# A change to a kernel

A Trainium2 kernel in raw Bass. Each change is traced through the code before it is run; then its result is given, and at the end why.

## The inputs

From the reference program:

~~~python
kernel_name = 'mk_gnn_ffn_d1_gnn_r32_15f210'
~~~

The reference program's inputs, by name, type and shape:

~~~text
x: float32 [256, 768]
src: int32 [8192]
dst: int32 [8192]
L0_gnn_W1: float32 [768, 6144]
L0_gnn_a_src1: float32 [8, 768]
L0_gnn_a_dst1: float32 [8, 768]
L0_gnn_b1: float32 [6144]
L0_gnn_W2: float32 [6144, 768]
L0_gnn_a_src2: float32 [1, 768]
L0_gnn_a_dst2: float32 [1, 768]
L0_gnn_b2: float32 [768]
L0_ffn_attn_q: float32 [4, 768, 768]
L0_ffn_attn_k: float32 [4, 768, 768]
L0_ffn_attn_v: float32 [4, 768, 768]
L0_ffn_attn_o: float32 [4, 768, 768]
L0_ffn_ffn_wi: float32 [4, 768, 96]
L0_ffn_ffn_wo: float32 [4, 96, 768]
L0_ffn_ln1: float32 [4, 768]
L0_ffn_ln2: float32 [4, 768]
L0_ffn_ln_f: float32 [768]
L0_ffn_rel_emb: float32 [32, 12]
L0_ffn_gate_w: float32 [2, 768, 8]
L0_ffn_moe_w1: float32 [2, 8, 768, 96]
L0_ffn_moe_w2: float32 [2, 8, 96, 768]
~~~

## The kernel

This version passes the check below. Parts that the changes do not touch are left out, as marked.

~~~python
from contextlib import ExitStack, contextmanager
import numpy as np
import concourse.bass as bass
from concourse import mybir
F32 = mybir.dt.float32
F32R = mybir.dt.float32r
BF16 = mybir.dt.bfloat16
I32 = mybir.dt.int32
ALU = mybir.AluOpType
ACT = mybir.ActivationFunctionType
AX = mybir.AxisListType.X
P = 128
N = 256
NB = N // P
D = 768
KC = D // P
HALF = D // 2
SLAB = KC * HALF
E = 8192
EC = E // P
GH = 8
L = 4
H = 12
DK = 64
F = 96
NE = 8
NBUCKET = 32
RING = 4
# ... lines 29 to 35 stand in the diff
BIG = 3e38
# ... lines 37 to 44 stand in the diff
        self.eng, self.sem, self.base, self.n = eng, sem, 0, 0
# ... lines 46 to 50 left out
    def loop(self, start, end, per):
        first = self.base + self.n
        with self.eng.Fori(start, end) as it:
            self.base, self.n = it * per + (first - start * per), 0
# ... lines 55 to 61 stand in the diff
            return ctx.enter_context(nc.sbuf_tensor(name, shape, dt))
        def sem(name):
            return ctx.enter_context(nc.semaphore(name))
        raw = sb("raw", [P, RING, SLAB])
        w_hi = sb("w_hi", [P, RING, SLAB], F32R)
        w_lo = sb("w_lo", [P, RING, SLAB], F32R)
        act_hi = sb("act_hi", [P, KC, N], F32R)
        act_lo = sb("act_lo", [P, KC, N], F32R)
# ... lines 70 to 73 left out
        ident = sb("ident", [P, P])
# ... lines 75 to 78 left out
        mv = sb("mv", [P, NB, 2])
# ... lines 80 to 88 stand in the diff
            def gsb(name, shape, dt=F32):
# ... lines 90 to 119 left out
        qT = sb("qT", [P, KC, N])
# ... lines 121 to 132 left out
        gel = qT[:, 0:2, :]
        hidc = qT[:, 2:4, :]
# ... lines 135 to 140 stand in the diff
        tied = sb("tied", [P, NB, NE, NE])
        rank = sb("rank", [P, NB, NE])
        gexp = sb("gexp", [P, NB, NE])
        gden = sb("gden", [P, NB])
        cw = sb("cw", [P, NB, NE])
        bank = [ctx.enter_context(nc.psum_tensor(f"bank{b}", [P, 512], F32)) for b in range(8)]
        dist_dram = nc.dram_tensor("dist_dram", (P, H, REL), F32, kind="Internal").ap()
        x_loaded = sem("x_loaded")
        small_loaded = sem("small_loaded")
        idx_loaded = sem("idx_loaded")
        raw_loaded = [sem(f"raw_loaded{r}") for r in range(RING)]
# ... lines 152 to 155 left out
        pool_const = sem("pool_const")
# ... lines 157 to 163 stand in the diff
        sq_ready = sem("sq_ready")
# ... lines 165 to 167 left out
        rms_row_ready = sem("rms_row_ready")
# ... lines 169 to 209 left out
        o_part = sem("o_part")
# ... lines 211 to 218 stand in the diff
        cw_ready = sem("cw_ready")
# ... lines 220 to 227 left out
        out_part = sem("out_part")
        final_ready = sem("final_ready")
        dve_step = sem("dve_step")
        xv = x.rearrange("(b p) d -> p b d", p=P)
# ... lines 232 to 238 stand in the diff
        def halves(b):
            return bank[b][:, :].rearrange("p (c n) -> p c n", c=2)
        def turned(c):
# ... lines 242 to 247 stand in the diff
        @block.sync
        def _(sp):
            sp.dma_start(res[:, :, :], xv).then_inc(x_loaded, 16)
            sp.dma_start(ident[:, :], ident_in).then_inc(x_loaded, 16)
            for r in range(RING):
# ... lines 253 to 264 stand in the diff
                load_pos(0, pos)
            with sp.Fori(0, L // 2) as it:
                for pos in range(AHEAD, PAIR_SLABS + AHEAD):
                    load_pos(it, pos)
            sp.wait_ge(final_ready, 2)
            sp.dma_start(ov, final[:, :, :]).then_inc(out_stored, 16)
            sp.wait_ge(out_stored, 16)
        @block.gpsimd
        def _(pool):
            pool.dma_start(idx_i[:, 0, :], src.rearrange("(p c) -> p c", p=P)).then_inc(idx_loaded, 16)
            pool.dma_start(idx_i[:, 1, :], dst.rearrange("(p c) -> p c", p=P)).then_inc(idx_loaded, 16)
# ... lines 276 to 279 left out
            def power(n):
                pool.wait_ge(rs_ready, n)
                nc.gpsimd.tensor_tensor(rs_out[:, :], rs_in[:, :], minus_half[:, :], ALU.pow)\
# ... lines 283 to 288 stand in the diff
            pool.dma_start(dist_dram.rearrange("p h r -> h p r"),
                           dist[:, :].unsqueeze(1).to_broadcast([H, P, REL])).then_inc(dist_stored, 16)
# ... lines 291 to 296 stand in the diff
            pool.wait_ge(agg2_full, 4)
            pool.wait_ge(dist_stored, 16)
            skew = bass.AP(tensor=dist_dram.tensor, offset=dist_dram.offset + P - 1,
# ... lines 300 to 310 stand in the diff
            act.dma_start(earlier[:, :, :], earlier_in.partition_broadcast(P)).then_inc(small_loaded, 16)
            def split(k, r, rows=P, n=SLAB, first=False):
                act.wait_ge(raw_loaded[r], 16 * (k + 1))
                if not first:
                    act.wait_ge(slab_used, k * 4 + (r - 3))
                nc.scalar.activation(w_hi[0:rows, r, 0:n], raw[0:rows, r, 0:n], ACT.Copy)\
                    .then_inc(hi_ready, 1)
            def split_pos(it, pos):
                split(it * (PAIR_SLABS // 4) + (GNN_SLABS // 4 + pos // 4), pos % 4, *slab_shape(pos))
# ... lines 320 to 327 left out
            def h_copy(i, g, slab, buf, b):
                half, tok = divmod(g, 2)
                if tok == 0:
                    act.wait_ge(h_part, i * 2 + (half + 1))
                else:
                    act.wait_ge(slab_used, slab + (half + 1))
                nc.scalar.activation(h_nat[:, buf, tok, cols(half)], bank[b][:, 0:HALF], ACT.Copy)\
                    .then_inc(h_ready, 1)
            def row_spread(i):
                act.wait_ge(alpha_ready, i + 1)
                nc.scalar.activation(srcrow[:, :, :],
                                     alpha[:, 0, :].unsqueeze(2).to_broadcast([P, NB, P]),
                                     ACT.Copy).then_inc(row_ready, 1)
# ... lines 341 to 345 left out
            def graph_pT(i):
                act.wait_ge(gpT_full, i + 1)
                nc.scalar.activation(gpT[:, :, :], halves(7), ACT.Copy).then_inc(gpT_ready, 1)
            def elu_bias(i, p):
# ... lines 350 to 352 left out
                for c in range(2):
                    col = i * KC + (2 * p + c)
                    nc.scalar.activation(elu_y[:, p % 2, c, :], halves(6 + p % 2)[:, c, :], ACT.Identity,
                                         bias=b1_sb[:, bass.ds(col, 1)]).then_inc(y_ready, 1)
# ... lines 357 to 373 left out
            def squares(m, g):
                half, tok = divmod(g, 2)
                act.wait_ge(res_ready, (m - 1) * 4 + (g + 1))
# ... lines 377 to 385 stand in the diff
                if row is not None:
                    act.wait_ge(rstd_ready, m + 2)
                    nc.scalar.activation(spread[:, :, :], rs_out[:, :].unsqueeze(2).to_broadcast([P, NB, P]),
                                         ACT.Copy).then_inc(spread_ready, 1)
                    act.wait_ge(row2_full, row)
                    nc.scalar.activation(rms_row[:, :], bank[3][:, 0:N], ACT.Copy).then_inc(rms_row_ready, 1)
# ... lines 392 to 400 left out
            nc.scalar.activation(dist[:, :], bank[0][0:H, 0:REL], ACT.Copy).then_inc(dist_ready, 1)
# ... lines 402 to 407 left out
            for b in range(NB):
                nc.scalar.activation(count[:, b, :], bank[2 + b][:, 0:N], ACT.Copy).then_inc(count_ready, 1)
# ... lines 410 to 447 left out
            def scores_exp(ly, hd):
                b = hd % PB
                act.wait_ge(max_ready, ly * H + (hd + 1))
# ... lines 451 to 454 left out
            def probT_copy(ly, hd):
                act.wait_ge(pT_full, ly * H + (hd + 1))
                if hd >= 2:
                    act.wait_ge(ctx_full, ly * (H // 2) + hd // 2)
                nc.scalar.activation(probT[:, hd % 2], halves(4 + hd % 2), ACT.Copy).then_inc(pT_ready, 1)
            def context_high(ly, j):
                act.wait_ge(ctx_full, ly * (H // 2) + (j + 1))
                nc.scalar.activation(hid_hi[:, j, :], bank[6 + j % 2][:, 0:N], ACT.Copy)\
                    .then_inc(ctx_hi_ready, 1)
            with act.Fori(0, L // 2) as it:
                for par in range(2):
                    ly = it * 2 + par
                    p0 = FIRST_POS[par]
# ... lines 468 to 471 left out
                    for g in range(4):
                        half, tok = divmod(g, 2)
                        if tok == 0:
                            act.wait_ge(v_part, ly * 2 + (half + 1))
                        else:
                            act.wait_ge(slab_used, pair_slab(it, p0 + 4 + half + 1))
                        nc.scalar.activation(v_nat[:, tok, cols(half)], bank[4 + g][:, 0:HALF], ACT.Copy,
# ... lines 479 to 487 stand in the diff
                        probT_copy(ly, hd)
                        if hd + 2 < H:
# ... lines 490 to 496 left out
                    norm_end(m + 1, ln2(ly), it * 3 + 3 if par == 1 else None)
                    if par == 0:
                        act.wait_ge(slab_used, pair_slab(it, WI_POS[0] + 1))
                        nc.scalar.activation(hid_hi[0:F, KC, :], bank[2][0:F, 0:N], ACT.Relu)\
                            .then_inc(base_hi_ready, 1)
# ... lines 502 to 507 stand in the diff
                    split_pos(it, p0 + 11)
# ... lines 509 to 511 left out
                    for b in range(NB):
                        nc.scalar.activation(cwx[:, b, :].rearrange("p (e f) -> p e f", e=NE),
                                             cw[:, b, :].unsqueeze(2).to_broadcast([P, NE, F]),
                                             ACT.Copy).then_inc(cwx_ready, 1)
# ... lines 516 to 521 left out
                    def expert_high(f):
                        act.wait_ge(weighted_ready, it * KC + (f + 1))
                        nc.scalar.activation(hid_hi[:, f, :], hidc[:, f % 2, :], ACT.Copy)\
                            .then_inc(m_hi_ready, 1)
# ... lines 526 to 537 stand in the diff
            squares(2 * L + 1, 3)
        @block.vector
        def _(dve):
# ... lines 541 to 543 left out
            def split(s, r, rows=P, n=SLAB):
# ... lines 545 to 551 stand in the diff
                for c in range(3 * half, 3 * half + 3):
                    dve.wait_ge(act_hi_ready, m * KC + (3 * half + (3 if c % 3 == 2 else 2)))
                    high = act_hi[:, c, :].bitcast(F32)
                    if weight is None:
                        ins = nc.vector.tensor_tensor(act_lo[:, c, :], turned(c), high, ALU.subtract)
# ... lines 557 to 564 left out
            def layernorm(t, to, n, done):
# ... lines 566 to 574 left out
                for g in range(4):
                    half, b = divmod(g, 2)
                    nc.vector.tensor_scalar(to[:, b, cols(half)], t[:, b, cols(half)], mv[:, b, 0:1],
                                            rs_out[:, b:b + 1], ALU.subtract, ALU.mult).then_inc(done, 1)
# ... lines 579 to 664 left out
            split(3, 3)
            for half in range(2):
                alphas(0, 0, half)
            split(4, 0)
            dve.wait_ge(count_ready, 2)
# ... lines 670 to 676 stand in the diff
            graph_norm(0)
            for half in range(2):
                alphas(1, 1, half)
            split(5, 1)
            with own.loop(0, (GH - 2) // 2, 2 * (2 + 2 + 3)) as it:
                for u in range(2):
                    i = it * 2 + u
                    elu_all(i)
# ... lines 685 to 691 stand in the diff
                    split(i * 4 + 9, 1)
# ... lines 693 to 699 stand in the diff
            for half in range(2):
                alphas(GH, 0, half)
            graph_max(GH)
            split_pos(0, 1)
            graph_norm(GH)
            for g in range(4):
                half, tok = divmod(g, 2)
# ... lines 707 to 715 left out
            def scores_max(ly, hd):
                b = hd % PB
                dve.wait_ge(s_full, ly * H + (hd + 1))
                dve.wait_ge(bias_loaded, 32)
                if hd >= PB:
                    dve.wait_ge(pT_full, ly * H + (hd - PB + 1))
# ... lines 722 to 729 left out
            def scores_norm(ly, hd):
                b = hd % PB
                dve.wait_ge(exp_ready, ly * (2 * H) + (2 * hd + 2))
# ... lines 733 to 737 left out
            def context_low(ly, j):
                dve.wait_ge(ctx_hi_ready, ly * (H // 2) + (j + 1))
# ... lines 740 to 746 stand in the diff
                    t = res[:, tok, cols(half)]
                    if scale:
                        ins = nc.vector.scalar_tensor_tensor(t, bank[g][:, 0:HALF], rs_out[:, tok:tok + 1], t,
                                                             ALU.mult, ALU.add)
# ... lines 751 to 758 stand in the diff
            def gate_weights(it):
                dve.wait_ge(logit_full, it + 1)
                for b in range(NB):
                    ins = nc.vector.tensor_scalar(lg[:, b, :], bank[6][:, b * NE:(b + 1) * NE],
# ... lines 763 to 775 left out
                nc.vector.tensor_tensor(lg[:, :, :], lg[:, :, :],
                                        lmax[:, :].unsqueeze(2).to_broadcast([P, NB, NE]),
                                        ALU.subtract).then_inc(lmax_ready, 1)
# ... lines 779 to 788 left out
            dense = 1 + H + 1
            with own.loop(0, L // 2, 2 * dense + 11) as it:
                for par in range(2):
                    ly = it * 2 + par
# ... lines 793 to 803 stand in the diff
                                dve.wait_ge(slab_used, pair_slab(it, p0 + half + 1))
                            n = 3 * half + c
                            t = qT if n < 6 else kT
# ... lines 807 to 818 stand in the diff
                        scores_norm(ly, hd)
                        if hd + 3 < H:
# ... lines 821 to 823 left out
                    context_low(ly, H // 2 - 1)
                    split_pos(it, p0 + 8)
# ... lines 826 to 833 stand in the diff
                        dve.wait_ge(base_hi_ready, ly + 1)
# ... lines 835 to 841 stand in the diff
                        continue
                    dve.wait_ge(slab_used, pair_slab(it, WI_POS[1] + 1))
                    dve.wait_ge(rms_row_ready, it * 3 + 3)
                    nc.vector.scalar_tensor_tensor(base[0:F, :], bank[2][0:F, 0:N], 0.0, rms_row[0:F, :],
# ... lines 846 to 850 left out
                    def expert_scaled(f):
                        if f % 3 < 2:
                            dve.wait_ge(m_part, it * 4 + (f // 3 * 2 + f % 3 + 1))
                        else:
                            dve.wait_ge(slab_used, pair_slab(it, W1_POS + f // 3 + 1))
# ... lines 856 to 858 left out
                                                ALU.mult).then_inc(scaled_ready, 1)
# ... lines 860 to 866 stand in the diff
                        if f >= 2:
# ... lines 868 to 870 left out
                            .then_inc(weighted_ready, 1)
# ... lines 872 to 889 stand in the diff
                                                        lnf_sb[:, :], ALU.mult, ALU.mult))
# ... lines 891 to 893 left out
        def _(pe):
            def split3(to, a_hi, a_lo, b_hi, b_lo, start, stop):
                nc.tensor.matmul(to, a_hi, b_hi, start=start, stop=False)
                nc.tensor.matmul(to, a_hi, b_lo, start=False, stop=False)
                return nc.tensor.matmul(to, a_lo, b_hi, start=False, stop=stop)
            def part(t, r, c, a, b, width=HALF):
                return t[:, r, c * width + a:c * width + b]
            def by_tokens(g, r, a_hi, a_lo, to, start=True, stop=True, ready=None):
                tok = slice(g % 2 * P, (g % 2 + 1) * P)
# ... lines 903 to 909 left out
            def by_features(to, r, a, b, width=HALF, ready=None, chunks=range(KC)):
                for c in chunks:
                    if ready is not None:
                        ready(c)
                    last = split3(to, part(w_hi, r, c, a, b, width), part(w_lo, r, c, a, b, width),
                                  act_hi[:, c, :], act_lo[:, c, :], c == 0, c == KC - 1)
                return last
            def turn_half(m, half, t):
                for c in range(3 * half, 3 * half + 3):
                    for b in range(NB):
                        last = nc.tensor.transpose(turned(c)[:, b * P:(b + 1) * P],
                                                   t[:, b, c * P:(c + 1) * P], ident[:, :])
                last.then_inc(nxT_full, 1)
# ... lines 923 to 933 stand in the diff
                    last.then_inc(slab_used if tok else h_part, 1)
                    if g == 0 and after_first is not None:
                        after_first()
            def source_row(i, wait_y=True):
                pe.wait_ge(row_ready, i + 1)
                if not (isinstance(i, int) and i == 0) and wait_y:
                    pe.wait_ge(y_ready, i * 6 - 2)
                for b in range(NB):
                    last = nc.tensor.transpose(bank[7][:, b * P:(b + 1) * P], srcrow[:, b, :], ident[:, :])
                last.then_inc(row_full, 1)
            def turn_weights(i):
                pe.wait_ge(gp_ready, i + 1)
                for s in range(NB):
                    for d in range(NB):
                        last = nc.tensor.transpose(halves(7)[:, s, d * P:(d + 1) * P],
                                                   e_sb[:, d, s * P:(s + 1) * P], ident[:, :])
                last.then_inc(gpT_full, 1)
            def aggregate(i, buf):
                pe.wait_ge(gpT_ready, i + 1)
                for p in range(3):
                    if p == 2:
                        pe.wait_ge(y_ready, i * 6 + 2)
                    for c in range(2):
                        for s in range(NB):
                            last = nc.tensor.matmul(halves(6 + p % 2)[:, c, :],
# ... lines 959 to 969 stand in the diff
                    if tok:
                        last.then_inc(slab_used, 1)
                    elif last_head:
                        last.then_inc(h_part, 1)
                    if g == 1 and between is not None:
                        between()
# ... lines 976 to 979 left out
            pe.wait_ge(x_loaded, 32)
# ... lines 981 to 991 stand in the diff
                    for k in range(4):
# ... lines 993 to 996 left out
                    last.then_inc(onehot_used, 1)
# ... lines 998 to 1004 stand in the diff
                nc.tensor.matmul(bank[b][:, 0:HALF], zeros[:, 0:P], zeros[:, 0:HALF], start=True, stop=False)
            turn_weights(0)
            with pe.Fori(0, (GH - 2) // 2) as it:
# ... lines 1008 to 1020 stand in the diff
# ... lines 1021 to 1026 left out
            def scores(ly, j):
                for b in range(2):
                    hd = 2 * j + b
                    rows = slice(b * DK, (b + 1) * DK)
                    if hd >= 4:
                        pe.wait_ge(max_ready, ly * H + (hd - 3))
                    for qb in range(NB):
                        last = nc.tensor.matmul(halves(2 * (j % 2) + b)[:, qb, :],
                                                qT[rows, j, qb * P:(qb + 1) * P], kT[rows, j, :],
                                                start=True, stop=True)
                    last.then_inc(s_full, 1)
            def turn_probs(ly, hd):
                pe.wait_ge(p_ready, ly * H + (hd + 1))
                if hd >= 2:
                    pe.wait_ge(pT_ready, ly * H + (hd - 1))
# ... lines 1042 to 1046 left out
            def context(ly, j):
                if j >= 2:
                    pe.wait_ge(ctx_lo_ready, ly * (H // 2) + (j - 1))
                for b in range(2):
                    hd = 2 * j + b
                    pe.wait_ge(pT_ready, ly * H + (hd + 1))
# ... lines 1053 to 1063 left out
            with pe.Fori(0, L // 2) as it:
                for par in range(2):
                    ly = it * 2 + par
# ... lines 1067 to 1074 stand in the diff
                    for n in (1, 2):
                        by_features(bank[n][:, 0:N], r, n * P, (n + 1) * P, chunks=early)
                    for n in range(3):
                        last = by_features(bank[n][:, 0:N], r, n * P, (n + 1) * P, chunks=late,
                                           ready=low(m) if n == 0 else None)
                        last.then_inc(slab_used if n == 2 else qk_part, 1)
                        if n == 0:
                            row_of_rms(it * 3 + (par + 1))
# ... lines 1083 to 1089 stand in the diff
                            pe.wait_ge(qk_ready, ly * 12 + (n - 3))
                        last = by_features(bank[n % 4][:, 0:N], (p0 + half) % RING, c * P, (c + 1) * P)
                        last.then_inc(slab_used if c == 2 else qk_part, 1)
# ... lines 1093 to 1099 stand in the diff
                    scores(ly, 0)
# ... lines 1101 to 1149 stand in the diff
                            last = by_features(bank[f % 4][:, 0:N], (W1_POS + half) % RING, c * P, (c + 1) * P,
                                               chunks=late if f < 2 else range(KC))
                            last.then_inc(slab_used if c == 2 else m_part, 1)
                            if f == 3:
                                pe.wait_ge(cwx_ready, it * 2 + 2)
                                for k in range(KC):
                                    for b in range(NB):
                                        last = nc.tensor.transpose(
                                            halves(4 + k // 2)[:, k % 2, b * P:(b + 1) * P],
                                            cwx[:, b, k * P:(k + 1) * P], ident[:, :])
# ... lines 1160 to 1166 stand in the diff
                    for g in range(4):
                        half, tok = divmod(g, 2)
                        ts = slice(tok * P, (tok + 1) * P)
                        to = bank[g][:, 0:HALF]
                        if g == 3:
                            turn_tokens(m + 2, 0)
                        last = split3(to, hid_hi[0:F, KC, ts], hid_lo[0:F, KC, ts], w_hi[0:F, wo, cols(half)],
                                      w_lo[0:F, wo, cols(half)], True, par == 0)
                        if par == 1:
                            ready = (lambda k: pe.wait_ge(m_lo_ready, it * KC + (k + 1))) if g == 0 else None
                            last = by_tokens(g, (W2_POS + half) % RING, hid_hi, hid_lo, to, start=False,
                                             ready=ready)
                        if tok == 0:
                            last.then_inc(out_part, 1)
                        elif par == 1:
                            last.then_inc(slab_used, 1 + half)
                        else:
                            last.then_inc(slab_used if half else out_part, 1)
def kernel(x, src, dst, **w):
# ... lines 1186 to 1190 left out
    def g(name):
        return np.asarray(w[name])
    slabs = np.zeros((SLABS, P, SLAB), np.float32)
    at = 0
    def put(t):
        nonlocal at
        slabs[at:at + len(t), :t.shape[1], :t.shape[2]] = t
        at += len(t)
    W1, W2 = g("L0_gnn_W1"), g("L0_gnn_W2")
    put(columns(W1[:, :D]))
    put(columns(W1[:, D:2 * D]))
    for i in range(GH):
        if i + 2 < GH:
            put(columns(W1[:, (i + 2) * D:(i + 3) * D]))
        put(columns(W2[i * D:(i + 1) * D]))
# ... lines 1206 to 1212 stand in the diff
            put(columns(g("L0_ffn_moe_w2")[m].reshape(NE * F, D)))
        put(g("L0_ffn_ffn_wo")[ly][None])
    far = np.abs(np.arange(-(N - 1), N))
    starts = list(range(1, 8)) + [int(np.ceil(8 * 2 ** (k / 2))) for k in range(8)]
    bucket = sum((far >= s).astype(np.int64) for s in starts) + 16 * (np.arange(-(N - 1), N) > 0)
    buckets = (np.arange(NBUCKET)[:, None] == bucket[None]).astype(np.float32)
    arrays = {
        "x": np.asarray(x), "src": np.asarray(src), "dst": np.asarray(dst), "slabs": slabs,
        "avec": np.stack([g("L0_gnn_a_src1"), g("L0_gnn_a_dst1")], axis=1),
        "a2": np.concatenate([g("L0_gnn_a_src2"), g("L0_gnn_a_dst2")]),
        "b1c": g("L0_gnn_b1").reshape(GH * KC, P).T,
        "b2": g("L0_gnn_b2"),
# ... lines 1225 to 1231 stand in the diff
        "buckets": buckets,
        "earlier": np.tril(np.ones((NE, NE), np.float32), -1),
# ... lines 1234 to 1244 left out
~~~

## The check

Each version is built for the chip and then run in the instruction-level simulator with its race detector on. The run must end, and the outputs must be finite and agree with the reference within bounds. A version can fail by a data race, a semaphore race, a deadlock, NaN or inf, wrong values, a read of memory that it has not written, or a refusal by the build. The simulator fills memory that was never written with NaN and refuses most reads of bytes that still belong to an earlier tile. The race detector takes semaphore waits and drains, with what follows from them, as order. Queue order serves between TensorE's matmuls and transposes, except in the row-tile case below; on another engine it does not order a compute instruction's write after an earlier compute instruction's read, whatever the distance. It also counts as data races, when nothing orders them, two engines on one PSUM bank and 32-partition quadrant, reads included; two matmuls from different row tiles of one tiling mode into one bank and quadrant; and two Pool instructions in which different Q7 cores both read or both write the same 16 partitions, the cores being counted from each operand's start partition. A wait on an engine's compute instruction covers its earlier compute instructions. Most reads of SBUF or PSUM bytes last written under another tensor's name are refused, padding included.

## Change 1, to the kernel above

~~~diff
--- before.py
+++ after.py
@@ -29,7 +29,6 @@
 GNN_SLABS = 4 * GH
 PAIR_SLABS = 24
 SLABS = GNN_SLABS + L // 2 * PAIR_SLABS + 2
-WI_COLS = KC * F
 REL = 2 * N - 1
 BW = REL - P + 1
 MASKED = -1e30
@@ -37,8 +36,10 @@
 FIRST_POS = (0, 10)
 WI_POS = (8, 18)
 WO_POS = (9, 23)
+WI_WIDTH = (F, F + NE)
 W1_POS, W2_POS = 19, 21
 AHEAD = 2
+POOL_SPLITS = ((7, 10, 11), (17, 20, 21, 22, 24, 25))
 PB = 4
 class Chain:
     def __init__(self, eng, sem):
@@ -55,7 +56,7 @@
             yield it
             assert self.n == per, (self.n, per)
         self.base, self.n = first + (end - start) * per, 0
-def build(nc, x, src, dst, slabs, avec, a2, b1c, b2, ln1c, ln2c, lnf, gate, rel, ident_in,
+def build(nc, x, src, dst, slabs, avec, a2, b1c, b2, ln1c, ln2c, lnf, rel, ident_in,
           iota_in, buckets_in, earlier_in, out):
     with ExitStack() as ctx:
         def sb(name, shape, dt=F32):
@@ -80,9 +81,6 @@
         b1_sb = sb("b1_sb", [P, GH * KC])
         ln1_sb = sb("ln1_sb", [P, (L + 1) * KC])
         ln2_sb = sb("ln2_sb", [P, L * KC])
-        gate_sb = sb("gate_sb", [P, L // 2 * KC * NE])
-        gate_hi = sb("gate_hi", [P, KC * NE], F32R)
-        gate_lo = sb("gate_lo", [P, KC * NE], F32R)
         earlier = sb("earlier", [P, NE, NE])
         holds = sb("holds", [P, H + 1])
         with ExitStack() as gctx:
@@ -135,6 +133,7 @@
         base = qT[:, 4, :]
         scaled = kT[:, 0:2, :]
         cwx = v_nat
+        logitT = qT[:, 5, :]
         lg = sb("lg", [P, NB, NE])
         lmax = sb("lmax", [P, NB])
         above = sb("above", [P, NB, NE, NE])
@@ -157,7 +156,7 @@
         rs_ready = sem("rs_ready")
         rstd_ready = sem("rstd_ready")
         hi_ready = sem("hi_ready")
-        lo_ready = sem("lo_ready")
+        lo_ready = [sem(f"lo_ready{r}") for r in range(RING)]
         slab_used = sem("slab_used")
         nx_ready = sem("nx_ready")
         res_ready = sem("res_ready")
@@ -211,8 +210,7 @@
         base_ready = sem("base_ready")
         base_hi_ready = sem("base_hi_ready")
         base_lo_ready = sem("base_lo_ready")
-        gate_hi_ready = sem("gate_hi_ready")
-        gate_lo_ready = sem("gate_lo_ready")
+        logitT_ready = sem("logitT_ready")
         logit_full = sem("logit_full")
         lmax_ready = sem("lmax_ready")
         gexp2_ready = sem("gexp2_ready")
@@ -232,7 +230,7 @@
         ov = out.rearrange("(b p) d -> p b d", p=P)
         def slab_shape(pos):
             if pos in WI_POS:
-                return P, KC * F
+                return P, KC * WI_WIDTH[WI_POS.index(pos)]
             if pos in WO_POS:
                 return F, D
             return P, SLAB
@@ -242,6 +240,8 @@
             return halves(4 + 2 * (c // 3) + c % 3 // 2)[:, c % 3 % 2, :]
         def cols(half):
             return slice(half * HALF, (half + 1) * HALF)
+        def pair_round(it, pos):
+            return it * (PAIR_SLABS // RING) + (GNN_SLABS // RING + pos // RING + 1)
         def pair_slab(it, pos):
             return it * PAIR_SLABS + (GNN_SLABS + pos)
         block = ctx.enter_context(nc.Block())
@@ -253,12 +253,12 @@
                 sp.dma_start(raw[:, r, :], slabs[r]).then_inc(raw_loaded[r], 16)
             with sp.Fori(1, GH) as k:
                 for r in range(RING):
-                    sp.wait_ge(lo_ready, k * 4 + (r - 3))
+                    sp.wait_ge(lo_ready[r], k)
                     sp.dma_start(raw[:, r, :], slabs[k * 4 + r]).then_inc(raw_loaded[r], 16)
             def load_pos(it, pos):
                 rows, n = slab_shape(pos)
                 r = pos % RING
-                sp.wait_ge(lo_ready, pair_slab(it, pos - 3))
+                sp.wait_ge(lo_ready[r], pair_round(it, pos) - 1)
                 sp.dma_start(raw[0:rows, r, 0:n], slabs[pair_slab(it, pos), 0:rows, 0:n])\
                     .then_inc(raw_loaded[r], 16)
             for pos in range(AHEAD):
@@ -283,6 +283,13 @@
                     .then_inc(rstd_ready, 1)
             def head_vectors(i, source):
                 pool.dma_start(av[:, :, :], source.partition_broadcast(P)).then_inc(av_loaded, 16)
+            def split(k, r, hi, rows=P, n=SLAB):
+                pool.wait_ge(hi_ready, hi)
+                nc.gpsimd.tensor_tensor(w_lo[0:rows, r, 0:n], raw[0:rows, r, 0:n],
+                                        w_hi[0:rows, r, 0:n].bitcast(F32), ALU.subtract)\
+                    .then_inc(lo_ready[r], 1)
+            def split_pos(it, pos):
+                split(pair_round(it, pos), pos % RING, pair_slab(it, pos + 1), *slab_shape(pos))
             power(1)
             head_vectors(0, avec[0])
             pool.wait_ge(dist_ready, 1)
@@ -291,6 +298,7 @@
             with pool.Fori(1, GH) as i:
                 pool.wait_ge(alpha_ready, i)
                 head_vectors(i, avec[i])
+                split(i + 1, 3, i * 4 + 4)
             pool.wait_ge(alpha_ready, GH)
             head_vectors(GH, a2)
             power(2)
@@ -300,11 +308,21 @@
                            ap=[[H * REL - 1, P], [REL, H], [1, BW]])
             pool.dma_start(bias[:, :, :], skew).then_inc(bias_loaded, 16)
             pool.dma_start(lnf_sb[:, :], lnf.partition_broadcast(P)).then_inc(bias_loaded, 16)
-            with pool.Fori(0, 2 * L + 1) as n:
-                power(n + 3)
+            power(3)
+            with pool.Fori(0, L // 2) as it:
+                for par in range(2):
+                    for pos in POOL_SPLITS[par][:2]:
+                        split_pos(it, pos)
+                    power(it * 4 + (2 * par + 4))
+                    if par == 0:
+                        power(it * 4 + 5)
+                    for pos in POOL_SPLITS[par][2:]:
+                        split_pos(it, pos)
+                    if par == 1:
+                        power(it * 4 + 7)
         @block.scalar
         def _(act):
-            for t, s_ in ((b1_sb, b1c), (ln1_sb, ln1c), (ln2_sb, ln2c), (gate_sb, gate),
+            for t, s_ in ((b1_sb, b1c), (ln1_sb, ln1c), (ln2_sb, ln2c),
                           (rel_sb, rel), (buckets, buckets_in)):
                 act.dma_start(t[:, :], s_).then_inc(small_loaded, 16)
             act.dma_start(b2_sb[:, :], b2.partition_broadcast(P)).then_inc(small_loaded, 16)
@@ -377,9 +395,10 @@
                 nc.scalar.activation(v_nat[:, tok, cols(half)], res[:, tok, cols(half)], ACT.Square,
                                      accum_out=ssq4[:, tok, half:half + 1]).then_inc(sq_ready, 1)
             def norm_begin(m, weight):
-                for g in range(3):
-                    squares(m, g)
+                squares(m, 0)
+                squares(m, 1)
                 act_high(m, 0, weight)
+                squares(m, 2)
             def norm_end(m, weight, row=None):
                 squares(m, 3)
                 act_high(m, 1, weight)
@@ -479,9 +498,6 @@
                                              scale=rs_out[:, tok:tok + 1]).then_inc(v_ready, 1)
                         if g == 0 or g == 2:
                             split_pos(it, p0 + 6 + half)
-                    if par == 1:
-                        nc.scalar.activation(gate_hi[:, :], gate_sb[:, bass.ds(it * (KC * NE), KC * NE)],
-                                             ACT.Copy).then_inc(gate_hi_ready, 1)
                     scores_exp(ly, 0)
                     scores_exp(ly, 1)
                     for hd in range(H):
@@ -502,6 +518,9 @@
                         split_pos(it, p0 + 11)
                         norm_begin(m + 2, ln1(ly + 1))
                         continue
+                    act.wait_ge(slab_used, pair_slab(it, WI_POS[1] + 1))
+                    nc.scalar.activation(logitT[F:F + NE, :], bank[2][F:F + NE, 0:N], ACT.Copy)\
+                        .then_inc(logitT_ready, 1)
                     act.wait_ge(base_ready, it + 1)
                     nc.scalar.activation(hid_hi[0:F, KC, :], base[0:F, :], ACT.Copy)\
                         .then_inc(base_hi_ready, 1)
@@ -526,12 +545,11 @@
                     expert_gelu(0)
                     expert_gelu(1)
                     split_pos(it, p0 + 12)
+                    split_pos(it, p0 + 13)
                     for f in range(KC):
                         expert_high(f)
                         if f + 2 < KC:
                             expert_gelu(f + 2)
-                        if f == 2:
-                            split_pos(it, p0 + 13)
                     split_pos(it, PAIR_SLABS)
                     split_pos(it, PAIR_SLABS + 1)
                     norm_begin(m + 2, ln1(ly + 1))
@@ -545,7 +563,7 @@
                 dve.wait_ge(hi_ready, s + 1)
                 nc.vector.tensor_tensor(w_lo[0:rows, r, 0:n], raw[0:rows, r, 0:n],
                                         w_hi[0:rows, r, 0:n].bitcast(F32), ALU.subtract)\
-                    .then_inc(lo_ready, 1)
+                    .then_inc(lo_ready[r], 1)
             def split_pos(it, pos):
                 split(pair_slab(it, pos), pos % 4, *slab_shape(pos))
             def act_low(m, half, weight=None):
@@ -670,7 +688,7 @@
             own.link(nc.vector.tensor_scalar(mask[:, :, :], count[:, :, :], 0.0, MASKED, ALU.is_equal,
                                              ALU.mult))
             graph_max(0)
-            dve.wait_ge(small_loaded, 8 * 16)
+            dve.wait_ge(small_loaded, 7 * 16)
             for b in range(NB):
                 ins = nc.vector.tensor_tensor(res[:, b, :], res[:, b, :], b2_sb[:, :], ALU.add)
             own.link(ins)
@@ -685,7 +703,6 @@
                     split(i * 4 + 6, 2)
                     graph_max(i + 1)
                     alphas(i + 2, u, 0)
-                    split(i * 4 + 7, 3)
                     graph_norm(i + 1)
                     split(i * 4 + 8, 0)
                     alphas(i + 2, u, 1)
@@ -693,7 +710,6 @@
             elu_all(GH - 2)
             split(GNN_SLABS - 2, 2)
             graph_max(GH - 1)
-            split(GNN_SLABS - 1, 3)
             graph_norm(GH - 1)
             elu_all(GH - 1)
             split_pos(0, 0)
@@ -740,7 +756,7 @@
                 nc.vector.tensor_tensor(hid_lo[:, j, :], bank[6 + j % 2][:, 0:N],
                                         hid_hi[:, j, :].bitcast(F32), ALU.subtract)\
                     .then_inc(ctx_lo_ready, 1)
-            def add_blocks(m, weight, announced, between=None, scale=False):
+            def add_blocks(m, weight, announced, scale=False):
                 for g, (full, value) in enumerate(announced):
                     half, tok = divmod(g, 2)
                     dve.wait_ge(full, value)
@@ -751,8 +767,6 @@
                     else:
                         ins = nc.vector.tensor_tensor(t, bank[g][:, 0:HALF], t, ALU.add)
                     ins.then_inc(res_ready, 1)
-                    if g == 1 and between is not None:
-                        between()
                     if g == 2:
                         act_low(m, 0, weight)
                 rms_start(m)
@@ -793,11 +807,11 @@
                     p0 = FIRST_POS[par]
                     m = it * 4 + (2 * par + 1)
                     act_low(m, 1, ln1(ly))
+                    dve.wait_ge(rms_row_ready, it * 3 + (par + 1))
                     for half in range(4):
-                        split_pos(it, p0 + 2 + half)
-                        if half == 0:
-                            dve.wait_ge(rms_row_ready, it * 3 + (par + 1))
                         for c in range(3):
+                            if c == 2:
+                                split_pos(it, p0 + 2 + half)
                             if c < 2:
                                 dve.wait_ge(qk_part, ly * 8 + (2 * half + c + 1))
                             else:
@@ -807,12 +821,6 @@
                             nc.vector.tensor_tensor(t[:, n % 6, :], bank[n % 4][:, 0:N], rms_row[:, :],
                                                     ALU.mult).then_inc(qk_ready, 1)
                     split_pos(it, p0 + 6)
-                    split_pos(it, p0 + 7)
-                    if par == 1:
-                        dve.wait_ge(gate_hi_ready, it + 1)
-                        nc.vector.tensor_tensor(gate_lo[:, :], gate_sb[:, bass.ds(it * (KC * NE), KC * NE)],
-                                                gate_hi[:, :].bitcast(F32), ALU.subtract)\
-                            .then_inc(gate_lo_ready, 1)
                     for hd in range(3):
                         scores_max(ly, hd)
                     for hd in range(H):
@@ -826,8 +834,7 @@
                     split_pos(it, p0 + 9)
                     add_blocks(m + 1, ln2(ly),
                                [(o_part, ly * 2 + 1), (slab_used, pair_slab(it, p0 + 7)),
-                                (o_part, ly * 2 + 2), (slab_used, pair_slab(it, p0 + 8))],
-                               lambda: split_pos(it, p0 + 10))
+                                (o_part, ly * 2 + 2), (slab_used, pair_slab(it, p0 + 8))])
                     act_low(m + 1, 1, ln2(ly))
                     dve.wait_ge(rstd_ready, m + 3)
                     if par == 0:
@@ -835,7 +842,6 @@
                         nc.vector.scalar_tensor_tensor(hid_lo[0:F, KC, :], bank[2][0:F, 0:N], 0.0,
                                                        hid_hi[0:F, KC, :].bitcast(F32), ALU.max, ALU.subtract)\
                             .then_inc(base_lo_ready, 1)
-                        split_pos(it, p0 + 11)
                         add_blocks(m + 2, ln1(ly + 1),
                                    [(out_part, it * 5 + 1), (out_part, it * 5 + 2), (out_part, it * 5 + 3),
                                     (slab_used, pair_slab(it, WO_POS[0] + 1))], scale=True)
@@ -860,7 +866,6 @@
                     gate_weights(it)
                     expert_scaled(0)
                     expert_scaled(1)
-                    split_pos(it, p0 + 11)
                     for f in range(KC):
                         dve.wait_ge(cwT_full, it * 3 + (f // 2 + 1))
                         dve.wait_ge(gelu_ready, it * KC + (f + 1))
@@ -872,18 +877,14 @@
                         if f + 2 < KC:
                             expert_scaled(f + 2)
                         if f == 0:
-                            split_pos(it, p0 + 12)
+                            split_pos(it, p0 + 13)
                         dve.wait_ge(m_hi_ready, it * KC + (f + 1))
                         nc.vector.tensor_tensor(hid_lo[:, f, :], hidc[:, f % 2, :],
                                                 hid_hi[:, f, :].bitcast(F32), ALU.subtract)\
                             .then_inc(m_lo_ready, 1)
-                        if f == 2:
-                            split_pos(it, p0 + 13)
-                    split_pos(it, PAIR_SLABS)
                     add_blocks(m + 2, ln1(ly + 1),
                                [(out_part, it * 5 + 4), (slab_used, pair_slab(it, W2_POS + 1)),
-                                (out_part, it * 5 + 5), (slab_used, pair_slab(it, WO_POS[1] + 1))],
-                               lambda: split_pos(it, PAIR_SLABS + 1))
+                                (out_part, it * 5 + 5), (slab_used, pair_slab(it, WO_POS[1] + 1))])
             dve.wait_ge(rstd_ready, 2 * L + 3)
             for b in range(NB):
                 own.link(nc.vector.scalar_tensor_tensor(final[:, b, :], res[:, b, :], rs_out[:, b:b + 1],
@@ -923,11 +924,11 @@
             def turn_tokens(m, half):
                 pe.wait_ge(res_ready, (m - 1) * 4 + (2 * half + 2))
                 turn_half(m, half, res)
-            def features(i, slab, r, after_first=None):
+            def features(i, rnd, r, after_first=None):
                 for g in range(4):
                     half, tok = divmod(g, 2)
                     if tok == 0:
-                        pe.wait_ge(lo_ready, slab + (half + 1))
+                        pe.wait_ge(lo_ready[r + half], rnd)
                     if g >= 2 or not (isinstance(i, int) and i == 0):
                         pe.wait_ge(h_ready, i * 4 + (g - 1))
                     last = by_tokens(g, r + half, act_hi, act_lo, bank[4 + g % 2][:, 0:HALF])
@@ -959,11 +960,11 @@
                                                     h_nat[:, buf, s, (2 * p + c) * P:(2 * p + c + 1) * P],
                                                     gpT[:, s, :], start=s == 0, stop=s == NB - 1)
                     last.then_inc(agg_full, 1)
-            def second_features(i, slab, r, last_head=False, between=None):
+            def second_features(i, rnd, r, last_head=False, between=None):
                 for g in range(4):
                     half, tok = divmod(g, 2)
                     if tok == 0:
-                        pe.wait_ge(lo_ready, slab + (half + 1))
+                        pe.wait_ge(lo_ready[r + half], rnd)
                     ready = (lambda c: pe.wait_ge(hid_lo_ready, i * 3 + (c // 2 + 1))) if g == 0 else None
                     last = by_tokens(g, r + half, hid_hi, hid_lo, bank[g][:, 0:HALF], start=False,
                                      stop=last_head, ready=ready)
@@ -981,11 +982,11 @@
             for half in range(2):
                 pe.wait_ge(nx_ready, 2 * half + 2)
                 turn_half(0, half, h_nat[:, 0])
-            pe.wait_ge(small_loaded, 8 * 16)
+            pe.wait_ge(small_loaded, 7 * 16)
             nc.tensor.matmul(bank[0][0:H, 0:REL], rel_sb[:, :], buckets[:, :], start=True, stop=True)\
                 .then_inc(dist_full, 1)
             pe.wait_ge(act_lo_ready, KC)
-            features(0, 0, 0)
+            features(0, 1, 0)
             with pe.Fori(0, EC // 8) as c:
                 for side in range(2):
                     pe.wait_ge(onehot_ready, c * 2 + (side + 1))
@@ -998,7 +999,7 @@
             for b in range(NB):
                 last = nc.tensor.matmul(bank[2 + b][:, 0:N], zeros[:, 0:P], zeros[:, 0:N], start=False, stop=True)
             last.then_inc(count_full, 1)
-            features(1, 2, 2, after_first=lambda: source_row(0))
+            features(1, 1, 2, after_first=lambda: source_row(0))
             pe.wait_ge(dist_ready, 1)
             pe.wait_ge(count_ready, 2)
             for b in range(4):
@@ -1008,13 +1009,13 @@
                 for u in range(2):
                     i = it * 2 + u
                     aggregate(i, u)
-                    features(i + 2, i * 4 + 4, 0, after_first=lambda: source_row(i + 1))
-                    second_features(i, i * 4 + 6, 2, between=lambda: turn_weights(i + 1))
+                    features(i + 2, i + 2, 0, after_first=lambda: source_row(i + 1))
+                    second_features(i, i + 2, 2, between=lambda: turn_weights(i + 1))
             aggregate(GH - 2, 0)
             source_row(GH - 1)
-            second_features(GH - 2, GNN_SLABS - 4, 0, between=lambda: turn_weights(GH - 1))
+            second_features(GH - 2, GH, 0, between=lambda: turn_weights(GH - 1))
             aggregate(GH - 1, 1)
-            second_features(GH - 1, GNN_SLABS - 2, 2, last_head=True)
+            second_features(GH - 1, GH, 2, last_head=True)
             source_row(GH)
             turn_weights(GH)
             pe.wait_ge(gpT_ready, GH + 1)
@@ -1067,8 +1068,10 @@
                     p0 = FIRST_POS[par]
                     m = it * 4 + (2 * par + 1)
                     early, late = range(0, 3), range(3, KC)
+                    def low_part(pos):
+                        pe.wait_ge(lo_ready[pos % RING], pair_round(it, pos))
                     low = lambda m_: lambda k: pe.wait_ge(act_lo_ready, m_ * KC + (k + 1))
-                    pe.wait_ge(lo_ready, pair_slab(it, p0 + 1))
+                    low_part(p0)
                     r = p0 % RING
                     by_features(bank[0][:, 0:N], r, 0, P, ready=low(m), chunks=early)
                     turn_tokens(m, 1)
@@ -1083,7 +1086,7 @@
                     for n in range(3, 12):
                         half, c = divmod(n, 3)
                         if c == 0:
-                            pe.wait_ge(lo_ready, pair_slab(it, p0 + half + 1))
+                            low_part(p0 + half)
                         if n == 3:
                             pe.wait_ge(rms_row_ready, it * 3 + (par + 1))
                         else:
@@ -1093,7 +1096,7 @@
                     for g in range(4):
                         half, tok = divmod(g, 2)
                         if tok == 0:
-                            pe.wait_ge(lo_ready, pair_slab(it, p0 + 4 + half + 1))
+                            low_part(p0 + 4 + half)
                         last = by_tokens(g, (p0 + 4 + half) % RING, act_hi, act_lo, bank[4 + g][:, 0:HALF])
                         last.then_inc(slab_used if tok else v_part, 1)
                     pe.wait_ge(qk_ready, ly * 12 + 12)
@@ -1101,49 +1104,48 @@
                     scores(ly, 1)
                     pe.wait_ge(v_ready, ly * 4 + 4)
                     for j in range(H // 2):
+                        if j + 2 < H // 2:
+                            scores(ly, j + 2)
                         turn_probs(ly, 2 * j)
                         turn_probs(ly, 2 * j + 1)
-                        if j + 2 < H // 2:
-                            scores(ly, j + 2)
                         context(ly, j)
                     for g in range(4):
                         half, tok = divmod(g, 2)
                         if tok == 0:
-                            pe.wait_ge(lo_ready, pair_slab(it, p0 + 6 + half + 1))
+                            low_part(p0 + 6 + half)
                         if g == 3:
                             turn_tokens(m + 1, 0)
                         ready = (lambda k: pe.wait_ge(ctx_lo_ready, ly * KC + (k + 1))) if g == 0 else None
                         last = by_tokens(g, (p0 + 6 + half) % RING, hid_hi, hid_lo, bank[g][:, 0:HALF],
                                          ready=ready)
                         last.then_inc(slab_used if tok else o_part, 1)
-                    pe.wait_ge(lo_ready, pair_slab(it, WI_POS[par] + 1))
+                    low_part(WI_POS[par])
                     wi = WI_POS[par] % RING
                     pe.wait_ge(res_ready, m * 4 + 3)
-                    by_features(bank[2][0:F, 0:N], wi, 0, F, width=F, ready=low(m + 1), chunks=early)
+                    width = WI_WIDTH[par]
+                    by_features(bank[2][0:width, 0:N], wi, 0, width, width=width, ready=low(m + 1), chunks=early)
                     turn_tokens(m + 1, 1)
                     if par == 1:
-                        pe.wait_ge(lo_ready, pair_slab(it, W1_POS + 1))
+                        low_part(W1_POS)
                         for f in range(2):
                             by_features(bank[f][:, 0:N], W1_POS % RING, f * P, (f + 1) * P, chunks=early)
-                    by_features(bank[2][0:F, 0:N], wi, 0, F, width=F, ready=low(m + 1), chunks=late)\
+                    by_features(bank[2][0:width, 0:N], wi, 0, width, width=width, ready=low(m + 1), chunks=late)\
                         .then_inc(slab_used, 1)
                     if par == 1:
-                        pe.wait_ge(gate_lo_ready, it + 1)
-                        for tok in range(NB):
-                            for c in range(KC):
-                                ts = slice(tok * P, (tok + 1) * P)
-                                gs = slice(c * NE, (c + 1) * NE)
-                                last = split3(bank[6][:, tok * NE:(tok + 1) * NE], act_hi[:, c, ts],
-                                              act_lo[:, c, ts], gate_hi[:, gs], gate_lo[:, gs],
-                                              c == 0, c == KC - 1)
-                        last.then_inc(logit_full, 1)
                         row_of_rms(it * 3 + 3)
                         for f in range(KC):
                             half, c = divmod(f, 3)
+                            if f == 1:
+                                pe.wait_ge(logitT_ready, it + 1)
+                                for b in range(NB):
+                                    last = nc.tensor.transpose(bank[6][:, b * NE:(b + 1) * NE],
+                                                               logitT[F:F + NE, b * P:(b + 1) * P],
+                                                               ident[F:F + NE, F:F + NE])
+                                last.then_inc(logit_full, 1)
                             if f == 2:
                                 pe.wait_ge(base_ready, it + 1)
                             if f == 3:
-                                pe.wait_ge(lo_ready, pair_slab(it, W1_POS + 2))
+                                low_part(W1_POS + 1)
                                 pe.wait_ge(rms_row_ready, it * 3 + 3)
                             if f >= 4:
                                 pe.wait_ge(scaled_ready, it * KC + (f - 3))
@@ -1160,7 +1162,7 @@
                                     if k % 2 == 1:
                                         last.then_inc(cwT_full, 1)
                     pe.wait_ge(base_lo_ready, ly + 1)
-                    pe.wait_ge(lo_ready, pair_slab(it, WO_POS[par] + 1))
+                    low_part(WO_POS[par])
                     if par == 1:
                         pe.wait_ge(scaled_ready, it * KC + KC)
                     wo = WO_POS[par] % RING
@@ -1206,7 +1208,10 @@
     for ly in range(L):
         for name in "qkvo":
             put(columns(g("L0_ffn_attn_" + name)[ly]))
-        put(g("L0_ffn_ffn_wi")[ly].reshape(KC, P, F).transpose(1, 0, 2).reshape(1, P, KC * F))
+        wi = g("L0_ffn_ffn_wi")[ly]
+        if ly % 2:
+            wi = np.concatenate([wi, g("L0_ffn_gate_w")[ly // 2]], axis=1)
+        put(wi.reshape(KC, P, -1).transpose(1, 0, 2).reshape(1, P, -1))
         if ly % 2:
             m = ly // 2
             put(columns(g("L0_ffn_moe_w1")[m].transpose(1, 0, 2).reshape(D, NE * F)))
@@ -1225,7 +1230,6 @@
         "ln1c": np.concatenate([g("L0_ffn_ln1").reshape(-1), g("L0_ffn_ln_f")]).reshape(-1, P).T,
         "ln2c": g("L0_ffn_ln2").reshape(L * KC, P).T,
         "lnf": g("L0_ffn_ln_f"),
-        "gate": g("L0_ffn_gate_w").reshape(L // 2, KC, P, NE).transpose(2, 0, 1, 3).reshape(P, -1),
         "rel": g("L0_ffn_rel_emb"),
         "ident": np.eye(P, dtype=np.float32),
         "iota": np.arange(N, dtype=np.float32),
~~~

### Trace

1. Hunks in order.
- Constants: `WI_WIDTH`, `POOL_SPLITS`; gate buffers and the `gate` input go; `logitT = qT[:, 5, :]`.
- `lo_ready` becomes four semaphores, one per ring slot; gate semaphores go, `logitT_ready` comes; `pair_round` is added.
- SP: reload waits use `lo_ready[r]`.
- Pool: new `split`; GNN slot-3 slabs and nine pair positions; `power` interleaved.
- ACT: one load fewer, `norm_begin` reordered, `logitT` copy, position 23 split earlier.
- DVE: the splits given to Pool are removed, 23 replaces 22 inside f == 0, `between` goes, the rms wait moves.
- PE: per-slot waits, scores issued before `turn_probs`, wider WI, logit transposes in bank 6.
- Host: gate columns joined to odd-layer `wi`.

2. Is every slab split exactly once? In the GNN, DVE keeps 0 to 5 and, for i = 0..5, 4i+6, 4i+8, 4i+9, then 30. Pool, for i = 1..7, takes 4i+3 with `i * 4 + 4`: 7, 11, ..., 31. In a pair, DVE has 2-6, 8, 9, 12-16, 18, 19, 23; Pool has 7, 10, 11, 17, 20, 21, 22, 24, 25. That is 15 + 9 = 24 positions, none twice.

3. Are the rounds right? `pair_round(0,0)` = 0 + 8 + 0 + 1 = 9, the ninth use of slot 0 (slab 32). `pair_round(1,25)` = 6 + 8 + 6 + 1 = 21 for slab 81, slot 1: 81//4 + 1 = 21. `features(i+2, i+2, 0)` at i = 3 uses slab 16, round 5. `second_features(GH-1, GH, 2)` uses slabs 30 and 31, round 8. All agree.

4. Can DVE and Pool increments on one `lo_ready[r]` meet the wrong wait? The split of the next slab in slot r needs its `hi_ready`, so its raw load, and the load waited on `lo_ready[r]` for the previous round. Increments of a slot are therefore serial.

5. Are Pool's operands legal? They are SBUF tensors starting at partition 0, 128 rows; no PSUM. Every Pool compute operand printed also starts at partition 0, so each Q7 core stays on its own 16 partitions. Pool's overwrite of `w_lo` follows ACT's split, which waited on `slab_used` for the slot's previous slab, so PE's old reads are ordered.

6. Can Pool's queue deadlock? It runs `power(3)`, then for it = 0: 7, 10, power 4, power 5, 11, 17, 20, power 6, 21, 22, 24, 25, power 7; it = 1 gives power 8..11. Position 10 used to be split by DVE inside `add_blocks`, before `rms_start`, so its `hi_ready` does not need power 4. Position 11 after power 5 delays only raw load 15. Positions 24 and 25 need W1 and W2 used, which precede the sums behind power 7. No cycle.

7. ACT's split of 23 before `expert_high(0)`: it waits for slab 19 to be used, which PE signals at f == 2. PE reaches f == 2 after `logitT_ready` and `base_ready`, both issued earlier. DVE's split of 23 within f == 0 finds that `hi_ready`. Closed.

8. Scores before `turn_probs`: at j = 2, heads 8 and 9 need `max_ready` 5 and 6. DVE's max of head 5 follows `scores_norm(2)` and needs `pT_full` 2, given at j = 0. At j = 3 the max of head 7 needs `pT_full` 4, given at j = 1. No cycle appears; bank reuse keeps its `max_ready` wait.

9. The gate path. WI output is `bank[2][0:104, 0:N]`, 6 × 104 = 624 columns of a 2304-wide slab. ACT reads partitions 96-103 while DVE reads 0-95: different quadrants, which the Trainium skill's PSUM page says do not collide. The transposes take K = 8 at partition 96, a permitted row position, and both use that same row tile. Bank 6 was last read for the chunks whose `act_lo_ready` PE already waited on. `logitT_ready` at f == 1 also precedes the f == 2 rewrite of bank 2. `qT[:, 5]` was last read by scores, earlier in PE order than the `slab_used` that ACT waits on.

10. `small_loaded`: five loop loads, `b2_sb` and `earlier` make 7, matching both printed waits. `norm_begin` now runs `act_high(m, 0, weight)` before `squares(m, 2)`; it depends on the first-half transposes, which need only two residual blocks. Closed.

11. One count on `lo_ready` formerly meant every earlier slab was also done, since DVE split in slab order. Does each weight read have its own slot wait now? Q/K has `low_part(p0)` and `low_part(p0 + half)`; V has `low_part(p0 + 4 + half)`; O has `low_part(p0 + 6 + half)`; WI, `low_part(W1_POS)` and `low_part(W1_POS + 1)` cover 18, 19 and 20. WO has `low_part(WO_POS[par])`.

12. W2 is positions 21 and 22, slots 1 and 2. Its matmul is `by_tokens(g, (W2_POS + half) % RING, hid_hi, hid_lo, to, start=False, ready=ready)`. The old line `pe.wait_ge(lo_ready, pair_slab(it, WO_POS[par] + 1))` at par 1 waited for slab 23, so 21 and 22 were included. The new line is `pe.wait_ge(lo_ready[3], pair_round(it, 23))`, which is 8 + 5 + 1 = 14 at it = 0. Slots 1 and 2 were last waited on at 14 (`low_part(17)`: 8 + 4 + 1 = 13) and 13 (`low_part(18)`: 13); the figure for slot 1 needs correction.

13. Correction: slot 1 was last waited on at 13, by position 17. Positions 21 and 22 are round 14, and no printed PE wait asks for 14 on `lo_ready[1]` or `lo_ready[2]`. The hunk shows every line between the cwT transposes and the `for g in range(4)` loop, and that loop is printed whole. The `by_tokens` middle lines are left out, but its signature carries no round or semaphore and it is shared with other slots.

14. Does another wait imply the order? Pool writes `w_lo` for 21 and 22 after `power(it*4+6)`. `ready` waits on `m_lo_ready` from DVE; DVE's split of 23 waits on `hi_ready`, which orders ACT's `w_hi` for 21 and 22 but not Pool. `scaled_ready` and `base_lo_ready` come from DVE, whose last printed Pool wait is `rstd_ready` for power 6, before those splits. SP's load of 25 waits on slot 1, but ACT's use of it also waits for W2's first slab to be used, so PE learns nothing from it. Position 22 has no such load before PE reads it.

15. So PE's `split3` reads `part(w_lo, ...)` of slots 1 and 2 while Pool's writes of them are unordered with it, in the first pair already. Engines are ordered only by semaphores, as the Trainium skill's architecture page states. Finite stale `w_lo` could also give wrong sums on a late schedule, but the missing order holds on every schedule.

16. Weighing: the joins in steps 2 to 10 close on the printed lines. The certain fault is the lost implied wait for W2's low parts. The forecast is a data race between Pool's `tensor_tensor` into `w_lo` and PE's W2 matmuls.

Verdict before the run: it fails with a data race (chance of passing: 5 in 100).

### Result

The version failed with a data race.

~~~text
RaceCondition: Single-core race (core 0)
READ(w_lo) without proper synchronization with prior op WRITE(w_lo) which is Pool instruction #41, but this READ is only synchronized with Pool instructions through #40.
Prior Instruction I-407 :  PL TensorTensor wait:S[hi_ready]>=R[Pool_tmp_404] out=[dt.float32r@w_lo_set+2304:[[9216, 128], [1, 2304]]] in=[dt.float32@raw_set+2304:[[9216, 128], [1, 2304]], dt.float32@w_hi_set+2304:[[9216, 128], [1, 2304]]] op=AluOpType.subtract  update:S[lo_ready1]++1
Current Instruction I-5650 :  PE Matmult out=[dt.float32@bank0_set:[[512, 128], [1, 384]]] in=[dt.float32r@w_lo_set+2304:[[9216, 128], [1, 384]], dt.float32r@hid_hi_set:[[1792, 128], [1, 128]]] start_tensor_calc=False stop_tensor_calc=False tile_size=(128, 128) tile_position=(0, 0) 
~~~

## Trying a fix

Steps 12 to 15 found this fault. `w_lo_set+2304` and `lo_ready1` are slot 1, position 21; the PE read into `bank0` from `hid_hi` is W2's g == 0. Pool #41 follows #40, likely position 20. Position 22 in slot 2 shares the slip.

~~~diff
--- before.py
+++ after.py
@@ -1176,4 +1176,6 @@
                                       w_lo[0:F, wo, cols(half)], True, par == 0)
                         if par == 1:
+                            if tok == 0:
+                                low_part(W2_POS + half)
                             ready = (lambda k: pe.wait_ge(m_lo_ready, it * KC + (k + 1))) if g == 0 else None
                             last = by_tokens(g, (W2_POS + half) % RING, hid_hi, hid_lo, to, start=False,
~~~

At g == 0 and g == 2 PE now waits for round 14 (20 in the second pair) on `lo_ready[1]` and `lo_ready[2]`, before either W2 half is read. Pool splits 21 and 22 before 24 and 25, so it needs nothing from W2 first. The next increment of slot 1, for 25, follows `slab_used` for 21, hence the wait. The remaining risk is a fault hidden behind this one in the logit path or the left-out lines. Chance of passing: 86 in 100.

The patched version passed the check.

The pass confirms that one wait per W2 slot supplies the missing order; it was not run on a chip. The patch cures the fault and adds no more order than the reads need: each wait asks for the split of the very slab that is read next. No part of the change is given up. Slot 2's wait was never tested alone. The printed lines show no other place to mend. One guess above was wrong: Pool #40 is not the split of position 20 but `power(it * 4 + 6)`, which stands between the splits of 20 and 21 and which DVE waits for through `rstd_ready`.

## Why change 1 failed

One wait that protected W2 before was `pe.wait_ge(lo_ready, pair_slab(it, WO_POS[par] + 1))`, whose count took in every slab through 23; while DVE split 21 and 22 itself, PE's wait on `scaled_ready` covered them too. The rule comes from the check, which wants a read ordered after the write, and from the Trainium skill's architecture page: engines run in parallel and synchronize only through semaphores, and unsynchronized access is a real hazard. A chip can therefore read old low parts; not run.

The trace in hindsight. The forecast was right, by the real cause; steps 12 to 14 decided it. Step 6 is false in "Position 11 after power 5 delays only raw load 15": it also holds back PE, which at par 1 waits `low_part(p0 + half)` with p0 = 10 and half = 1, that is position 11. Step 12 gave slot 1 as last waited on "at 14"; the value is 13, as step 13 corrected. Step 14 is false in "Position 22 has no such load before PE reads it": in the first pair SP's next load after 25 is the next pair's position 2, in slot 2, which waits only on 22's split; ACT's split of it still waits for slab 22 to be used, so the conclusion stands. The first run settles that no left-out line in `by_tokens` orders slot 1, a doubt step 13 had left. Steps 6, 8 and 9 closed deadlock and bank questions partly over left-out lines; the failing run did not settle them, but the patched version passed with those lines unchanged, so the check found no deadlock and no bank or row-tile race there.

To carry over. When one counting semaphore is split into one per ring slot and the producers move to two engines, list every read that an earlier cumulative wait covered, and give a wait on its own slot to each one that no other chain of waits orders after its write.
